# A change to a kernel

A Trainium2 kernel in Tile. Each change is traced through the code before it is run; then its result is given, and at the end why.

## The inputs

From the reference program:

~~~python
kernel_name = 'mk_gnn_preln_d2_gnn_r32_2545f6'
~~~

The reference program's inputs, by name, type and shape:

~~~text
x: float32 [3125, 64]
src: int32 [103125]
dst: int32 [103125]
edge_weight: float32 [103125]
node_vec: float32 [3125]
L0_gnn_w11: float32 [64, 64]
L0_gnn_b11: float32 [64]
L0_gnn_w12: float32 [64, 64]
L0_gnn_b12: float32 [64]
L0_gnn_w21: float32 [64, 128]
L0_gnn_b21: float32 [128]
L0_gnn_w22: float32 [128, 64]
L0_gnn_b22: float32 [64]
L0_gnn_w31: float32 [64, 64]
L0_gnn_b31: float32 [64]
L0_gnn_w32: float32 [64, 64]
L0_gnn_b32: float32 [64]
L1_gnn_init_w: float32 [64, 128]
L1_gnn_init_b: float32 [128]
L1_gnn_te_w1: float32 [128, 128]
L1_gnn_te_b1: float32 [128]
L1_gnn_te_w2: float32 [128, 128]
L1_gnn_te_b2: float32 [128]
L1_gnn_gat_w0: float32 [128, 256]
L1_gnn_att_src0: float32 [8, 32]
L1_gnn_att_dst0: float32 [8, 32]
L1_gnn_gat_b0: float32 [256]
L1_gnn_adj_w0: float32 [128, 256]
L1_gnn_adj_b0: float32 [256]
L1_gnn_bn_g0: float32 [256]
L1_gnn_bn_b0: float32 [256]
L1_gnn_gat_w1: float32 [256, 256]
L1_gnn_att_src1: float32 [8, 32]
L1_gnn_att_dst1: float32 [8, 32]
L1_gnn_gat_b1: float32 [256]
L1_gnn_adj_w1: float32 [256, 256]
L1_gnn_adj_b1: float32 [256]
L1_gnn_bn_g1: float32 [256]
L1_gnn_bn_b1: float32 [256]
L1_gnn_gat_w2: float32 [256, 128]
L1_gnn_att_src2: float32 [8, 16]
L1_gnn_att_dst2: float32 [8, 16]
L1_gnn_gat_b2: float32 [128]
L1_gnn_adj_w2: float32 [256, 128]
L1_gnn_adj_b2: float32 [128]
L1_gnn_bn_g2: float32 [128]
L1_gnn_bn_b2: float32 [128]
L1_gnn_out_w: float32 [128, 64]
L1_gnn_out_b: float32 [64]
~~~

## The kernel

This version passes the check below. Parts that the changes do not touch are left out, as marked.

~~~python
from contextlib import ExitStack
import math
import numpy as np
import concourse.bass as bass
import concourse.tile as tile
from concourse import mybir
from concourse._compat import with_exitstack
F32 = mybir.dt.float32
BF16 = mybir.dt.bfloat16
I32 = mybir.dt.int32
AF = mybir.ActivationFunctionType
ALU = mybir.AluOpType
AX = mybir.AxisListType
PSUM = bass.MemoryType.PSUM
ENG = mybir.EngineType
P = 128
N = 3125
E = 103125
NT = 25
Q = 125
NP = NT * P
D0 = 64
H = 8
LD = 128
GC = 4
GE = GC * P
J = 806
NG = (E + NT * (GE - 1)) // GE
NSLOT = NG * GE
BLK = 512
LN_EPS = 1e-5
BN_EPS = 1e-5
SLOPE = 0.2
GAP = 60.0
NEG = -1e30
CAPS = (64, 44, 42, 40, 39, 38, 37, 36, 36, 35, 34, 34, 33, 33, 32, 31, 31, 30, 30, 29, 28, 27, 26, 25, 23)
CMAX = max(CAPS)
NC = sum(CAPS)
BINS = CMAX + 1
MORE = (44, 24, 22, 21, 20, 19, 18, 17, 17, 16, 16, 15, 15, 14, 14, 13, 13, 13, 12, 11, 11, 10, 10, 8, 7)
RMAX = 48
SHIFT = 10
SG = 8
IN_BLOCKS = "a count of block starts, between 1 and 25, less 1"
def blocks():
    return [(c, min(BLK, NP - c)) for c in range(0, NP, BLK)]
class Base:
    def __init__(self, ctx, tc, ins, out):
        self.tc, self.nc, self.ins, self.out = tc, tc.nc, ins, out
        self.consts = ctx.enter_context(tc.tile_pool(name="consts", bufs=1))
        self.constants()
    def constants(self):
        nc, c = self.nc, self.consts
        self.diff = c.tile([P, P], I32, name="diff")
        nc.gpsimd.iota(self.diff, pattern=[[1, P]], base=0, channel_multiplier=-1)
        self.ident = c.tile([P, P], F32, name="ident")
        nc.vector.tensor_scalar(self.ident, self.diff, 0.0, None, op0=ALU.is_equal)
        self.after = c.tile([P, P], F32, name="after")
        nc.vector.tensor_scalar(self.after, self.diff, 0.0, None, op0=ALU.is_gt)
        self.ones = c.tile([P, P], F32, name="ones")
        nc.vector.memset(self.ones, 1.0)
        self.iota = c.tile([P, P], F32, name="iota")
        nc.gpsimd.iota(self.iota, pattern=[[1, P]], base=0, channel_multiplier=0, allow_small_or_imprecise_dtypes=True)
        self.x = c.tile([P, NT, D0], F32, name="x")
    def weight(self, pool, name, k=1):
        ap = self.ins[name]
        p = ap.shape[0] // k
        t = pool.tile([p, k, ap.shape[1]], F32, name=name)
        self.nc.sync.dma_start(t, ap.rearrange("(k p) f -> p k f", k=k))
        return t
    def column(self, pool, name, k=1):
        ap = self.ins[name]
        t = pool.tile([ap.shape[0] // k, k], F32, name=name)
        with self.nc.allow_non_contiguous_dma(reason="a vector, once"):
            self.nc.scalar.dma_start(t, ap.rearrange("(k p) -> p k", k=k))
        return t
    def row(self, pool, name):
        ap = self.ins[name]
        if len(ap.shape) == 2:
            ap = ap.rearrange("a b -> (a b)")
        t = pool.tile([P, ap.shape[0]], F32, name=name)
        self.nc.scalar.dma_start(t, ap.partition_broadcast(P))
        return t
    def load_x(self):
        nc, x = self.nc, self.ins["x"]
        full = N // P * P
        nc.vector.memset(self.x[:, NT - 1], 0.0)
        nc.scalar.dma_start(self.x[:, : NT - 1], x[:full].rearrange("(t p) d -> p t d", p=P))
        nc.scalar.dma_start(self.x[: N - full, NT - 1], x[full:])
    def norm_relu(self, pool):
        nc = self.nc
        wide = [P, NT, D0]
        m = pool.tile([P, NT], F32, name="ln_m")
        v = pool.tile([P, NT], F32, name="ln_v")
        sq = pool.tile(wide, F32, name="ln_sq")
        nc.vector.reduce_sum(m, self.x, axis=AX.X)
# ... lines 97 to 99 left out
        nc.vector.reduce_sum(v, sq, axis=AX.X)
# ... lines 101 to 105 left out
    def store_rows(self, table, rows, t0, t1):
        self.nc.sync.dma_start(table[t0 * P : t1 * P].rearrange("(t p) d -> p t d", p=P), rows[:, t0:t1])
    def mlp(self, io, acc, weights, F, last, t0, out):
# ... lines 109 to 112 left out
        p1 = ps.tile([F, BLK], F32, name="p1", tag="mm")
        nc.tensor.matmul(p1[:, :w], w1, acc, start=True, stop=True)
        h1 = io.tile([F, BLK], F32, name="gin_h1", bufs=2)
        nc.scalar.activation(h1[:, :w], p1[:, :w], AF.Relu, bias=b1)
        p2 = ps.tile([P, BLK // P, D0], F32, name="p2", tag="mm")
# ... lines 118 to 125 left out
    def embed(self, pool, io, xt):
# ... lines 127 to 129 left out
        b20 = pool.tile([P, 1], F32, name="b20")
        nc.vector.tensor_add(b20, b2, b0)
        wave = pool.tile([P, 2], F32, name="wave")
# ... lines 133 to 137 left out
        for c0, w in blocks():
            n = min(w, N - c0)
            t = io.tile([P, BLK], F32, name="em_t")
# ... lines 141 to 144 left out
            k = io.tile([P, BLK], F32, name="em_k")[:, :w]
# ... lines 146 to 151 left out
            p1 = ps.tile([P, BLK], F32, name="p1", tag="mm")
            nc.tensor.matmul(p1[:, :w], w1, k, start=True, stop=True)
            s = io.tile([P, BLK], F32, name="em_s")[:, :w]
            nc.scalar.activation(s, p1[:, :w], AF.Sigmoid, bias=b1)
            nc.vector.scalar_tensor_tensor(s, p1[:, :w], b1, s, op0=ALU.add, op1=ALU.mult)
            p2 = ps.tile([P, BLK], F32, name="p2", tag="mm")
            nc.tensor.matmul(p2[:, :w], w2, s, start=True, stop=True)
            nc.scalar.activation(xt[:, c0 : c0 + w], p2[:, :w], AF.Identity, bias=b20)
    def add_features(self, pool, io, xt):
        nc, ps = self.nc, self.ps
        w0 = self.weight(pool, "L1_gnn_init_w")[:, 0]
        for c0, w in blocks():
            ht = io.tile([D0, BLK], F32, name="ht")
            for i in range(w // P):
                pt = ps.tile([D0, P], F32, name="pt", tag="tr")
                nc.tensor.transpose(pt, self.h[:, c0 // P + i], self.ident)
                nc.scalar.copy(ht[:, i * P : (i + 1) * P], pt)
            p = ps.tile([P, BLK], F32, name="p1", tag="mm")
            nc.tensor.matmul(p[:, :w], w0, ht[:, :w], start=True, stop=True)
            nc.vector.tensor_add(xt[:, c0 : c0 + w], xt[:, c0 : c0 + w], p[:, :w])
    def lrelu(self, out, z):
        self.nc.vector.scalar_tensor_tensor(out, z, SLOPE, z, op0=ALU.mult, op1=ALU.max)
    def project(self, pool, io, layer, K, D, xt, xw, als, ald):
        nc, ps = self.nc, self.ps
        C = D // H
# ... lines 177 to 179 left out
        S = 5
        for t0 in range(0, NT, S):
            for t in range(t0, t0 + S):
                p = ps.tile([P, D], F32, name="pw", tag="mm")
# ... lines 184 to 186 left out
            for a, o in ((a_s, als), (a_d, ald)):
                m = io.tile([P, S, D], F32, name="am", bufs=2)
# ... lines 189 to 195 left out
    def close(self, pool, io, layer, K, D, xt, yt, parts, spare):
        nc, ps = self.nc, self.ps
        KO = D // P
# ... lines 199 to 201 left out
        bias = pool.tile([P, KO], F32, name="bias")
        nc.vector.tensor_add(bias, gb, ab)
        for c0, w in blocks():
            t0, n = c0 // P, w // P
            given = parts(t0, n)
            for ko in range(KO):
                f = slice(ko * P, (ko + 1) * P)
                p = ps.tile([P, BLK], F32, name="p1", tag="mm")
# ... lines 210 to 218 left out
        for ko in range(KO):
            y = yt[ko]
            st = pool.tile([P, 4], F32, name="st", bufs=2)
# ... lines 222 to 230 left out
            for c0, w in blocks():
                v = y[:, c0 : c0 + w]
                s = io.tile([P, BLK], F32, name="bn_s", bufs=2)[:, :w]
# ... lines 234 to 237 left out
    def finish(self, pool, io, xt):
# ... lines 239 to 241 left out
        for t0 in range(0, NT, 4):
            n = min(4, NT - t0)
            p = ps.tile([P, 4, D0], F32, name="p2", tag="mm")
# ... lines 245 to 253 left out
class General(Base):
    def __init__(self, base, ctx):
        self.__dict__.update(base.__dict__)
        c = ctx.enter_context(self.tc.tile_pool(name="general", bufs=1))
        self.ps = ctx.enter_context(self.tc.tile_pool(name="ps", bufs=2, space=PSUM))
        self.src = c.tile([P, NG * GC], I32, name="src")
        self.rec = c.tile([P, NG * GC, 4], F32, name="rec")
        self.bins = c.tile([1, NG], I32, name="bins")
        self.table = self.tc.dram_tile([NP, D0], F32, name="table")
    def order_edges(self):
        nc, tc, ps = self.nc, self.tc, self.ps
        rec_d = tc.dram_tile([NSLOT + P, 4], F32, name="rec_d")
        with tc.tile_pool(name="order", bufs=1) as sp:
# ... lines 267 to 271 left out
            def load(name, dt, fill):
                t, ap = sp.tile([P, J], dt, name=f"in_{name}"), self.ins[name]
                nc.vector.memset(t, fill)
                for a, b in ((0, 112), (112, 127)):
                    nc.sync.dma_start(t[a:b], ap[a * J : b * J].rearrange("(p j) -> p j", j=J))
                nc.sync.dma_start(t[127:128, : E - 127 * J], ap[127 * J :].rearrange("(p j) -> p j", p=1))
                return t
# ... lines 279 to 281 left out
            ti = sp.tile([P, J], I32, name="ti")
            tf = sp.tile([P, J], F32, name="tf")
            nc.vector.tensor_scalar(ti, dst, 7, None, op0=ALU.arith_shift_right)
            nc.vector.tensor_copy(tf, ti)
            oh = sp.tile([P, NT, J], BF16, name="oh")
            for b in range(NT):
                nc.vector.tensor_scalar(oh[:, b], tf, float(b), None, op0=ALU.is_equal)
            run = sp.tile([P, 1 + NT * J], F32, name="run")
# ... lines 290 to 294 left out
            r = sp.tile([P, J, 4], F32, name="r")
# ... lines 296 to 301 left out
            cnt = sp.tile([P, NT], F32, name="cnt")
            nc.vector.tensor_sub(cnt, run[:, J : 1 + NT * J : J], before)
            pp = ps.tile([P, 2, NT], F32, name="pp", tag="mm")
            nc.tensor.matmul(pp[:, 0], self.after, cnt, start=True, stop=True)
            nc.tensor.matmul(pp[:, 1], self.ones, cnt, start=True, stop=True)
            room_i = sp.tile([P, NT], I32, name="room_i")
            nc.vector.tensor_scalar(room_i, pp[:, 1], float(GE - 1), None, op0=ALU.add)
            nc.vector.tensor_scalar(room_i, room_i, 9, 9, op0=ALU.arith_shift_right, op1=ALU.logical_shift_left)
            room = sp.tile([P, NT], F32, name="room")
            nc.vector.tensor_copy(room, room_i)
            first = sp.tile([P, NT], F32, name="first")
# ... lines 313 to 315 left out
            base = sp.tile([P, NT], F32, name="base")
# ... lines 317 to 319 left out
            start = sp.tile([1, NG], F32, name="start")
            nc.gpsimd.iota(start, pattern=[[GE, NG]], base=0, channel_multiplier=0, allow_small_or_imprecise_dtypes=True)
            ge = sp.tile([1, NG, NT], BF16, name="ge")
# ... lines 323 to 325 left out
            nb = sp.tile([1, NG], F32, name="nb")
# ... lines 327 to 354 left out
    def gather(self, out, table, column, idx=None):
        idx = self.src if idx is None else idx
        self.nc.gpsimd.indirect_dma_start(
            out=out, out_offset=None, in_=table,
            in_offset=bass.IndirectOffsetOnAxis(ap=idx[:, column : column + 1], axis=0),
        )
    def block_of(self, g, *engines):
        return self.nc.values_load(
            self.bins[0:1, g : g + 1], engines=engines, min_val=0, max_val=NT - 1,
            skip_runtime_bounds_check_because=IN_BLOCKS,
        )
    def gin(self, pool, io, layer, last):
# ... lines 367 to 369 left out
        F = w1.shape[1]
        acc = pool.tile([D0, NT, P], F32, name="gin_acc", bufs=2)
        for t in range(NT):
            pt = ps.tile([D0, P], F32, name="pt", tag="tr")
            nc.tensor.transpose(pt, self.h[:, t], self.ident)
            nc.scalar.copy(acc[:, t], pt)
        for g in range(NG):
            rows = io.tile([P, GC, D0], F32, name="gin_rows", bufs=6)
            to = io.tile([P, GC, P], F32, name="gin_to", bufs=3)
            pa = ps.tile([D0, P], F32, name="pa", tag="agg")
# ... lines 380 to 394 left out
    def exact_max(self, pool, io, als_d, als, top):
        nc, tc, ps = self.nc, self.tc, self.ps
        nc.vector.tensor_copy(top, als)
        with tc.For_i(0, NG, 1) as g:
            idx = io.tile([P, GC], I32, name="gm_idx")
            loc = io.tile([P, GC], F32, name="gm_loc")
# ... lines 401 to 404 left out
            val = io.tile([P, GC, H], F32, name="gm_val")
            at = top[:, bass.ds(self.block_of_dynamic(g), 1), :]
            for c in range(GC):
                self.gather(val[:, c], als_d, c, idx)
                to = io.tile([P, P], F32, name="gm_to")
                nc.vector.tensor_scalar(to, self.iota, loc[:, c : c + 1], None, op0=ALU.is_equal)
                off = io.tile([P, P], F32, name="gm_off")
                nc.vector.tensor_scalar(off, to, -NEG, NEG, op0=ALU.mult, op1=ALU.add)
                best = io.tile([P, H], F32, name="gm_best")
                for h0 in range(0, H, 4):
                    pm = ps.tile([P, 4, P], F32, name="pm", tag="tr")
                    for i in range(4):
                        v = io.tile([P, P], F32, name="gm_v")
# ... lines 418 to 423 left out
    def block_of_dynamic(self, g):
        return self.nc.values_load(
            self.bins[0:1, bass.ds(g, 1)], engines=[ENG.DVE], min_val=0, max_val=NT - 1,
            skip_runtime_bounds_check_because=IN_BLOCKS,
        )
    def gat(self, pool, io, layer, K, D, xt, yt):
        nc, tc, ps = self.nc, self.tc, self.ps
        C, W, S = D // H, D + H, 5
        acc = pool.tile([P, NT, W], F32, name="acc")
        als = acc[:, :, D:W]
        bdm = pool.tile([P, NT, 2 * H], F32, name="bdm")
# ... lines 435 to 439 left out
        m8 = pool.tile([P, H], F32, name="m8")
        nc.vector.reduce_max(m8, als.rearrange("p t h -> p h t"), axis=AX.X)
        pt = ps.tile([P, P], F32, name="pt", tag="tr")
        nc.tensor.transpose(pt[:H], m8, self.ident)
        m1 = pool.tile([H, 1], F32, name="m1")
        nc.vector.reduce_max(m1, pt[:H], axis=AX.X)
        pt = ps.tile([P, H], F32, name="pt", tag="tr")
        nc.tensor.transpose(pt, m1.to_broadcast([H, P]), self.ident[:H, :H])
        nc.vector.tensor_copy(m8, pt)
        own = pool.tile([P, NT, H], F32, name="own")
        z = pool.tile([P, NT, H], F32, name="z")
# ... lines 451 to 455 left out
        far = pool.tile([P, 1], F32, name="far")
        nc.vector.reduce_max(far, z, axis=AX.XY)
        pt = ps.tile([1, P], F32, name="pt", tag="tr")
        nc.tensor.transpose(pt, far, self.ident)
        nc.vector.reduce_max(far[:1], pt, axis=AX.X)
        flag = pool.tile([1, 1], I32, name="flag")
# ... lines 462 to 475 left out
        for g in range(NG):
            rows = io.tile([P, GC, W], F32, name="rows", bufs=4)
            for c in range(GC):
                self.gather(rows[:, c], tab, g * GC + c)
            to = io.tile([P, GC, P], F32, name="to", bufs=3)
# ... lines 481 to 484 left out
            pt = ps.tile([P, GC, P], F32, name="pto", tag="tr")
            for c in range(GC):
                nc.tensor.transpose(pt[:, c], to[:, c], self.ident)
            tt = io.tile([P, GC, P], F32, name="tt", bufs=2)
            nc.scalar.copy(tt, pt)
            pl = ps.tile([P, GC, 2 * H], F32, name="pl", tag="lg")
# ... lines 491 to 493 left out
            l = io.tile([P, GC, H], F32, name="l", bufs=2)
# ... lines 495 to 498 left out
            msg = io.tile([P, GC, W], F32, name="msg", bufs=2)
            nc.scalar.activation(msg[:, :, D:], l, AF.Exp)
            pa = ps.tile([P, W], F32, name="pa", tag="agg")
# ... lines 502 to 510 left out
        def parts(t0, n):
            a = acc[:, t0 : t0 + n, :D].rearrange("p t (h c) -> p t h c", c=C)
            nc.vector.tensor_tensor(a, a, own[:, t0 : t0 + n, :, None].to_broadcast([P, n, H, C]), op=ALU.mult)
            return [acc[:, t0 : t0 + n, :D]]
        self.close(pool, io, layer, K, D, xt, yt, parts, acc)
class Fast(Base):
    def __init__(self, base, ctx):
        self.__dict__.update(base.__dict__)
        self.keep = ctx.enter_context(self.tc.tile_pool(name="keep", bufs=1))
        self.node = self.keep.tile([P, NT, 4], I32, name="node")
        self.place = self.keep.tile([P, NT], I32, name="place")
        self.flag = self.keep.tile([1, 1], I32, name="flag")
        self.bad = self.keep.tile([P, 8], F32, name="bad")
        self.edges = self.tc.dram_tile([P * J + P, 2], F32, name="edges")
        self.adj = self.tc.dram_tile([NP * NP + NC * P, 1], F32, name="adj")
        self.hot = self.tc.dram_tile([NT, Q, NP], BF16, name="hot")
        self.adj_rows = self.adj[: NP * NP].rearrange("(s d) f -> s (d f)", d=NP)
    def search(self):
        nc, tc = self.nc, self.tc
        with tc.tile_pool(name="search", bufs=1) as sp, tc.tile_pool(name="search_ps", bufs=1, space=PSUM) as ps:
            def load(name, dt, fill):
                t, ap = sp.tile([P, J], dt, name=f"in_{name}"), self.ins[name]
                nc.vector.memset(t, fill)
                for a, b in ((0, 112), (112, 127)):
                    nc.sync.dma_start(t[a:b], ap[a * J : b * J].rearrange("(p j) -> p j", j=J))
                nc.sync.dma_start(t[127:128, : E - 127 * J], ap[127 * J :].rearrange("(p j) -> p j", p=1))
                return t
            zero = sp.tile([P, NP], F32, name="zero")
            nc.gpsimd.memset(zero, 0.0)
            dst = load("dst", I32, 1 << 20)
            d = sp.tile([P, J], F32, name="d")
# ... lines 542 to 545 left out
            both = sp.tile([P, J + 1, 2], F32, name="both")
# ... lines 547 to 554 left out
            step = sp.tile([P, J], F32, name="step")
            nc.vector.tensor_sub(step[:, 1:], d[:, : J - 1], d[:, 1:])
            nc.vector.reduce_max(bad[:, 0:1], step[:, 1:], axis=AX.X)
            ends = sp.tile([P, 2, P], F32, name="ends")
            for i, j in enumerate((0, J - 1)):
                pt = ps.tile([P, P], F32, name="pt", bufs=2)
# ... lines 561 to 563 left out
            over = sp.tile([P, P - 1], F32, name="over")
            nc.vector.tensor_sub(over, lasts[:, : P - 1], firsts[:, 1:])
            nc.vector.reduce_max(bad[:, 1:2], over, axis=AX.X)
            n = sp.tile([P, NT], F32, name="n")
            nc.gpsimd.iota(n, pattern=[[P, NT]], base=0, channel_multiplier=1, allow_small_or_imprecise_dtypes=True)
            under = sp.tile([P, NT, P], F32, name="under")
# ... lines 570 to 572 left out
            row = sp.tile([P, NT], F32, name="row")
            nc.vector.reduce_sum(row, under, axis=AX.X)
            nc.vector.tensor_scalar(row, row, -1.0, 0.0, op0=ALU.add, op1=ALU.max)
            rowi = sp.tile([P, NT], I32, name="rowi")
            nc.vector.tensor_copy(rowi, row)
            start = sp.tile([P, NT + 1], F32, name="start")
            nc.vector.memset(start[:, NT:], float(E))
            cnt = sp.tile([P, NT], F32, name="cnt")
            for t in range(NT):
                r = sp.tile([P, J], F32, name="r", bufs=6)
# ... lines 583 to 589 left out
            shift = sp.tile([P, 2, P], F32, name="shift")
            nc.vector.tensor_scalar(shift[:, 0], self.diff, -1.0, None, op0=ALU.is_equal)
            nc.vector.tensor_scalar(shift[:, 1], self.diff, float(P - 1), None, op0=ALU.is_equal)
            nx = ps.tile([P, NT], F32, name="nx")
            nc.tensor.matmul(nx, shift[:, 0], start[:, :NT], start=True, stop=False)
            nc.tensor.matmul(nx, shift[:, 1], start[:, 1:], start=False, stop=True)
            deg = sp.tile([P, NT], F32, name="deg")
# ... lines 597 to 605 left out
    def rank(self, sp, ps, count, caps, bad):
        nc = self.nc
        bins = sp.tile([P, BINS], F32, name="bins")
        nc.gpsimd.iota(bins, pattern=[[-1, BINS]], base=CMAX, channel_multiplier=0, allow_small_or_imprecise_dtypes=True)
        oh = sp.tile([P, BINS, NT], F32, name="oh")
# ... lines 611 to 614 left out
        ahead = sp.tile([P, BINS * NT], F32, name="ahead")
        tot = sp.tile([P, BINS * NT], F32, name="tot")
        for c0 in range(0, BINS * NT, BLK):
            w = min(BLK, BINS * NT - c0)
            for lhs, o in ((self.after, ahead), (self.ones, tot)):
                pp = ps.tile([P, BLK], F32, name="pp", tag="pp", bufs=2)
                nc.tensor.matmul(pp[:, :w], lhs, flat[:, c0 : c0 + w], start=True, stop=True)
                nc.scalar.copy(o[:, c0 : c0 + w], pp[:, :w])
        run = sp.tile([P, BINS * NT], F32, name="run")
# ... lines 624 to 626 left out
        most = sp.tile([P, BINS], F32, name="most")
# ... lines 628 to 632 left out
        nc.vector.reduce_max(bad, most, axis=AX.X)
# ... lines 634 to 636 left out
        pl = sp.tile([P, NT], F32, name="pl")
        nc.vector.reduce_sum(pl, run.rearrange("p (d t) -> p t d", t=NT), axis=AX.X)
        nc.vector.tensor_copy(self.place, pl)
    def slots(self):
        nc, tc = self.nc, self.tc
        keep = self.keep
        self.perm = keep.tile([P, NT], I32, name="perm")
        self.idx = keep.tile([P, NT, RMAX], I32, name="idx")
        self.lane = keep.tile([P, NT, NT], F32, name="lane")
        self.void = keep.tile([P, NT, NT + 1], F32, name="void")
        self.none = keep.tile([1, 256 + H], F32, name="none")
        self.celli = keep.tile([P, NC], I32, name="celli")
        self.val = keep.tile([P, NC], F32, name="val")
        self.identb = keep.tile([P, P], BF16, name="identb")
# ... lines 651 to 656 left out
        with tc.tile_pool(name="slots", bufs=1) as sp, tc.tile_pool(name="slots_ps", bufs=1, space=PSUM) as ps:
            under = [sp.tile([P, NT, CMAX], F32, name=f"under{i}") for i in range(2)]
            self.scatter(by_place, [(self.node[:, t], self.place[:, t : t + 1]) for t in range(NT)])
            node = sp.tile([P, NT, 4], I32, name="node_at")
            nc.sync.dma_start(node, by_place.rearrange("(t p) f -> p t f", p=P))
            nodei = sp.tile([P, NT], I32, name="nodei")
            nc.vector.tensor_copy(nodei, node[:, :, 0])
            at = sp.tile([P, NT], I32, name="at")
            nc.vector.tensor_scalar(at, node[:, :, 1], 2.0, None, op0=ALU.mult)
            deg = sp.tile([P, NT], F32, name="deg_at")
            nc.vector.tensor_copy(deg, node[:, :, 2])
            k = sp.tile([P, CMAX], F32, name="k")
            nc.gpsimd.iota(k, pattern=[[1, CMAX]], base=0, channel_multiplier=0, allow_small_or_imprecise_dtypes=True)
            sw = sp.tile([P, NC, 2], F32, name="sw")
            taken = sp.tile([P, NC], F32, name="taken")
# ... lines 672 to 678 left out
            src = sp.tile([P, NC], F32, name="src")
            nc.vector.scalar_tensor_tensor(src, sw[:, :, 0], -float(NP), taken, op0=ALU.add, op1=ALU.mult)
            wgt = sp.tile([P, NC], F32, name="wgt")
            nc.vector.tensor_tensor(wgt, sw[:, :, 1], taken, op=ALU.mult)
            nodef = sp.tile([P, NT], F32, name="nodef")
            nc.vector.tensor_copy(nodef, node[:, :, 0])
            spare = sp.tile([P, NC], F32, name="spare")
# ... lines 686 to 688 left out
            cell = sp.tile([P, NC], F32, name="cell")
# ... lines 690 to 696 left out
            src_p = ps.tile([P, NC], F32, name="src_p")
            nc.scalar.copy(src_p, src)
            wgt_p = ps.tile([P, NC + CMAX], F32, name="wgt_p")
            nc.scalar.copy(wgt_p[:, :NC], wgt)
            order = sp.tile([P, CMAX], F32, name="order")
# ... lines 702 to 704 left out
            def weigh(t):
                n, c = CAPS[t], spans[t]
                wide = [P, n, n]
                same, part = (
                    sp.tile([P, CMAX * CMAX], F32, name=m, bufs=b)[:, : n * n].rearrange("p (i j) -> p i j", j=n)
                    for m, b in (("same", 2), ("part", 1))
                )
                nc.vector.tensor_tensor(
                    same, src[:, c, None].to_broadcast(wide), src_p[:, None, c].to_broadcast(wide), op=ALU.is_equal
                )
                nc.vector.tensor_tensor(part, same, order_p[:, None, :n].to_broadcast(wide), op=ALU.mult)
                again = sp.tile([P, CMAX], F32, name="again", bufs=2)[:, :n]
                nc.vector.reduce_max(again, part, axis=AX.X)
                nc.vector.tensor_tensor(again, again, order_p[:, :n], op=ALU.is_equal)
                nc.vector.tensor_tensor(again, again, taken[:, c], op=ALU.mult)
                nc.vector.tensor_tensor(again, again, cell[:, c], op=ALU.mult)
                nc.vector.tensor_tensor(celli[:, c], again, spare[:, c], op=ALU.add)
                nc.vector.tensor_tensor(same, same, wgt_p[:, None, c].to_broadcast(wide), op=ALU.mult)
                nc.vector.reduce_sum(val[:, c], same, axis=AX.X)
            def put(t):
                for q in range(spans[t].start, spans[t].stop):
                    self.scatter(self.adj, [(val[:, q : q + 1], celli[:, q : q + 1])], "adj")
# ... lines 727 to 729 left out
            key = sp.tile([P, NC], F32, name="key")
            slot = sp.tile([P, NC], F32, name="slot")
            nc.gpsimd.iota(slot, pattern=[[1, NC]], base=0, channel_multiplier=0, allow_small_or_imprecise_dtypes=True)
            ends = sp.tile([P, NT], F32, name="ends")
# ... lines 734 to 738 left out
            key_p = ps.tile([P, NC], F32, name="key_p")
            nc.scalar.copy(key_p, key)
            NF = (NT + 7) // 8 * 8
            tops = sp.tile([P, NT, NF], F32, name="tops")
            nc.vector.memset(tops, -1.0)
            more = sp.tile([P, NT], F32, name="more")
            row = sp.tile([P, NT, RMAX + 1], F32, name="row")
            nc.vector.memset(row, 0.0)
            nc.vector.tensor_copy(row[:, :, RMAX], nodef)
            for t, c in enumerate(spans):
                n = CAPS[t]
                wide = [P, NT, n]
# ... lines 751 to 754 left out
                nc.vector.tensor_tensor(u, u, key_p[:, None, c].to_broadcast(wide), op=ALU.mult)
                nc.vector.reduce_max(tops[:, t, :NT], u, axis=AX.X)
            for t, c in enumerate(spans):
                for i in range(0, NF, 8):
                    nc.vector.match_replace(key[:, c], tops[:, t, i : i + 8], key[:, c], 0.0)
                left = sp.tile([P, CMAX], F32, name="left", bufs=2)[:, : CAPS[t]]
# ... lines 761 to 767 left out
            worst = sp.tile([P, 2], F32, name="worst")
            nc.vector.reduce_max(worst[:, 0:1], self.bad[:, :5], axis=AX.X)
            pt = ps.tile([1, P], F32, name="pt1", tag="pp", bufs=2)
            nc.tensor.transpose(pt, worst[:, 0:1], self.ident)
            nc.vector.reduce_max(worst[:1, 1:2], pt, axis=AX.X)
            nc.vector.tensor_scalar(self.flag, worst[:1, 1:2], 0.0, None, op0=ALU.is_le)
            for t in range(3, NT):
# ... lines 775 to 783 left out
            lanes = sp.tile([P, NT, NF], F32, name="lanes")[:Q]
            nc.sync.dma_start(lanes, tops_d[:N].rearrange("(t p) f -> p t f", p=Q))
            rows = sp.tile([P, NT, RMAX + 1], F32, name="rows_at")
            nc.sync.dma_start(rows, rows_d.rearrange("(t p) f -> p t f", p=P))
            int_ = sp.tile([P, NT, RMAX], I32, name="int")
            block = sp.tile([P, NT], F32, name="block")
            nc.gpsimd.iota(block, pattern=[[Q, NT]], base=1, channel_multiplier=0, allow_small_or_imprecise_dtypes=True)
            lane, void = self.lane[:Q], self.void[:Q]
            nc.vector.tensor_copy(int_[:Q, :, :NT], lanes[:, :, :NT])
# ... lines 793 to 800 left out
            src = sp.tile([P, NT, RMAX], F32, name="src_at")
            nc.vector.tensor_copy(src, int_)
            off = sp.tile([P, NT, RMAX], F32, name="off")
            nc.vector.tensor_scalar(off, src, 0.0, float(N + 1), op0=ALU.is_equal, op1=ALU.mult)
            nc.vector.scalar_tensor_tensor(self.idx, src, -1.0, off, op0=ALU.add, op1=ALU.add)
    def hots(self, pool, ps):
        nc = self.nc
        by_srcs = [pool.tile([P, NT, P], BF16, name=f"by_src{i}")[:Q] for i in range(2)]
        for a in by_srcs:
            nc.gpsimd.memset(a[:, :, Q:], 0.0)
        iota = ps.tile([P, P], F32, name="iota_p", bufs=1)
        nc.scalar.copy(iota, self.iota)
        for t in range(NT):
            oh = pool.tile([P, NT, P], BF16, name="oh", bufs=2)[:Q, :, :Q]
# ... lines 815 to 820 left out
            for s0 in range(0, NT, 8):
                n = min(8, NT - s0)
                pt = ps.tile([P, 8, P], BF16, name="pt", tag="mm")
                for i in range(n):
                    nc.tensor.transpose(pt[:Q, i, :Q], oh[:, s0 + i], self.identb[:Q, :Q])
                nc.scalar.copy(by_src[:, s0 : s0 + n, :Q], pt[:Q, :n, :Q])
            nc.sync.dma_start(self.hot[t], by_src.rearrange("p s d -> p (s d)"))
    def scatter(self, table, rows, group="place"):
        for row, idx in rows:
            st = self.nc.gpsimd.indirect_dma_start(
                out=table, out_offset=bass.IndirectOffsetOnAxis(ap=idx, axis=0), in_=row, in_offset=None
            )
            if group:
                self.tc.declare_no_dep(st.ins, group=group, reason="each has a row of its own")
                self.tc.add_to_no_dep_group(group, st.ins)
    def fetch(self, out, table, idx):
        self.nc.gpsimd.indirect_dma_start(
            out=out, out_offset=None, in_=table, in_offset=bass.IndirectOffsetOnAxis(ap=idx, axis=0)
        )
    def gin(self, pool, io, layer, last, h, out):
        nc, ps, L = self.nc, self.ps, f"L0_gnn_%s{layer}%d"
        ap = self.ins[L % ("w", 1)]
        F = ap.shape[1]
        w1 = pool.tile([2 * D0, F], F32, name=f"gin_w{layer}")
# ... lines 845 to 848 left out
        for t0, t1 in ((0, 8), (8, 16), (16, NT)):
            n = (t1 - t0) * P
            pa = ps.tile([2 * D0, 3, BLK], F32, name="pa", tag="gin").rearrange("p b c -> p (b c)")
            cols = [(c, min(BLK, n - c)) for c in range(0, n, BLK)]
            for s0 in range(0, NT, 2):
                two = range(s0, min(s0 + 2, NT))
                tiles = []
                for s in two:
                    a = io.tile([P, 9 * P], F32, name="adj_t", bufs=8)
                    nc.sync.dma_start(a[:, :n], self.adj_rows[s * P : (s + 1) * P, t0 * P : t1 * P])
                    tiles.append(a)
                for c, w in cols:
                    for i, s in enumerate(two):
                        nc.tensor.matmul(
                            pa[i * D0 : (i + 1) * D0, c : c + w], h[:, s], tiles[i][:, c : c + w], start=s0 == 0,
                            stop=s0 + i >= NT - 2 and i == 1,
                        )
            for t in range(t0, t1):
                c = (t - t0) * P
                nc.tensor.matmul(
                    pa[:D0, c : c + P], h[:, t], self.ident, start=False, stop=(c + P) % BLK == 0 or t == t1 - 1
                )
            for c, w in cols:
                acc = io.tile([2 * D0, BLK], F32, name="gin_acc", bufs=2)
                nc.scalar.copy(acc[:, :w], pa[:, c : c + w])
                self.mlp(io, acc[:, :w], (w1, w2, b1, b2), F, last, t0 + c // P, out)
    def gat(self, layer, K, D, xt, yt):
        nc, tc = self.nc, self.tc
        C, W, KO = D // H, D + H, D // P
# ... lines 878 to 883 left out
        with ExitStack() as ctx:
            pool = ctx.enter_context(tc.tile_pool(name=f"gat{layer}", bufs=1))
            split = [pool.tile([P, NT, W], BF16, name=f"split{i}")[:Q] for i in range(3)]
            ald = pool.tile([P, NT, H], F32, name="ald")[:Q]
            stat = pool.tile([P, NT, 2 * H], F32, name="stat")[:Q]
            back = pool.tile([P, NT, 2 * H], F32, name="back")[:Q]
            gb, ab, bg, bb = (self.column(pool, name(n), KO) for n in ("gat_b", "adj_b", "bn_g", "bn_b"))
            bias = pool.tile([P, KO], F32, name="bias")
# ... lines 892 to 894 left out
            with tc.tile_pool(name=f"gat_a{layer}", bufs=2) as ap, tc.tile_pool(
                name=f"gat_ps_a{layer}", bufs=3, space=PSUM
            ) as ps:
                gw = ap.tile([P, K, W + H], F32, name="gw", bufs=1)
# ... lines 899 to 901 left out
                for i, n in enumerate(("att_src", "att_dst")):
                    a = self.row(ap, name(n))
                    m = ap.tile([P, K, D], F32, name="am")
# ... lines 905 to 908 left out
                S = 5
                for t0 in range(0, NT, S):
                    row = ap.tile([P, S, W], F32, name="row")[:Q]
                    for t in range(t0, t0 + S):
                        p = ps.tile([P, BLK], F32, name="pw", tag="mm")[:Q, : W + H]
# ... lines 914 to 920 left out
                    left = ap.tile([P, S, W], F32, name="left", bufs=1)[:Q]
# ... lines 922 to 925 left out
                for c0, w in blocks():
                    for ko in range(KO):
                        p = ps.tile([P, BLK], F32, name="p1", tag="mm")
# ... lines 929 to 933 left out
                        d = ap.tile([P, BLK], F32, name="dense")
                        nc.scalar.activation(d[:, :w], p[:, :w], AF.Identity, bias=bias[:, ko : ko + 1])
                        nc.sync.dma_start(dense[ko, :, c0 : c0 + w], d[:, :w])
            with tc.tile_pool(name=f"gat_sum{layer}", bufs=2) as io, tc.tile_pool(
# ... lines 938 to 940 left out
            with tc.tile_pool(name=f"gat_io{layer}", bufs=2) as io, tc.tile_pool(
# ... lines 942 to 944 left out
    def add_edges(self, io, ps, layer, D, xt, yt, split, ald, stat, tab, ald_d, res, more):
        nc = self.nc
        C, W = D // H, D + H
        HALF = NT // 2
        NS = NT + 1
        two = xt[0].bitcast(BF16)
        hot = [two[:, :NP], two[:, NP:], io.tile([P, NP], BF16, name="hot", bufs=1)]
        tiles = [a[:Q, : HALF * W].rearrange("p (s w) -> p s w", w=W) for a in (xt[1], yt[0], yt[1])]
        def load(t):
            nc.sync.dma_start(hot[t % 3][:Q], self.hot[t])
        def gather(t, s0, n, rows):
            for i in range(0, n, 2):
                g = ps.tile([P, 2, BLK], F32, name="g", tag="g", bufs=2)
                for j in range(2):
                    s = s0 + i + j
                    one = hot[t % 3][:Q, s * P : s * P + Q] if s < NT else self.identb[:Q, :Q]
                    for k, a in enumerate(split):
                        nc.tensor.matmul(g[:Q, j, :W], one, a[:, t if s == NT else s], start=k == 0, stop=k == 2)
                nc.scalar.copy(rows[:, i : i + 2], g[:Q, :, :W])
        def parts(t):
            last = io.tile([P, 2, W], F32, name="last")[:Q]
            return [(0, HALF, tiles[2 * t % 3]), (HALF, HALF, tiles[(2 * t + 1) % 3]), (2 * HALF, 2, last)]
        def logits(name, n, rows=P):
            a = ps.tile([P, BLK], F32, name=name, tag=name)[:rows]
            half = BLK // 2
            e = a[:, BLK - n * H :] if n * H > half else a[:, half : half + n * H]
            l = io.tile([P, n * H], F32, name=f"l{name}", bufs=1)[:rows] if n * H > half else a[:, : n * H]
            return (v.rearrange("p (k h) -> p k h", h=H) for v in (l, e))
        def bend(l, n):
            z = io.tile([P, RMAX, H], F32, name="z")[: l.shape[0], :n]
            nc.vector.tensor_scalar(z, l, SLOPE, None, op0=ALU.mult)
            nc.vector.tensor_tensor(l, l, z, op=ALU.max)
        def weigh(t, now):
            l, e = logits("le1", NS, Q)
            wide = [Q, NS, H]
            for s0, n, rows in now:
                nc.vector.tensor_tensor(
                    l[:, s0 : s0 + n], rows[:, :, D:], ald[:, t, None, :].to_broadcast([Q, n, H]), op=ALU.add
                )
            nc.vector.tensor_tensor(l, l, self.void[:Q, t, :, None].to_broadcast(wide), op=ALU.add)
            bend(l, NS)
            self.exps(l, e, stat[:, t])
            return e
        def times(rows, e, s0, n):
            r = rows[:, :n, :D].rearrange("p k (h c) -> p k h c", c=C)
            nc.vector.tensor_tensor(r, r, e[:, s0 : s0 + n, :, None].to_broadcast([*r.shape[:3], C]), op=ALU.mult)
        def add_part(pa, e, s0, n, rows):
            times(rows, e, s0, n)
            m = n // 2 if s0 == 0 else n
            if m < n:
                nc.vector.tensor_add(rows[:, :m, :D], rows[:, :m, :D], rows[:, m:n, :D])
            for j in range(m):
                nc.tensor.matmul(
                    pa, self.ident[:Q, :Q], rows[:, j, :D], start=s0 + j == 0, stop=s0 + n == NS and j == m - 1
                )
        late = []
        def others(t):
            at = io.tile([P, H], F32, name="at", bufs=3)
            self.fetch(at, ald_d, self.perm[:, t : t + 1])
            groups = []
            for k0 in range(0, MORE[t], SG):
                rows = io.tile([P, SG, W], F32, name="rows", bufs=MORE[0] // SG + 1)
                n = min(SG, MORE[t] - k0)
                for k in range(n):
                    self.fetch(rows[:, k], tab, self.idx[:, t, k0 + k : k0 + k + 1])
                groups.append((rows, k0, n))
            if len(late) > 1:
                self.scatter(*late.pop(0))
            return at, groups
        def add_others(t, at, groups):
            l, e = logits("le2", MORE[t])
            for rows, k0, n in groups:
                nc.vector.tensor_tensor(
                    l[:, k0 : k0 + n], rows[:, :n, D:], at[:, None, :].to_broadcast([P, n, H]), op=ALU.add
                )
            bend(l, MORE[t])
            o = io.tile([P, D + 2 * H], F32, name="o2", bufs=4)
            self.exps(l, e, o[:, D:])
            pa = ps.tile([P, D], F32, name="pa2", tag="pa2")
            for rows, k0, n in groups:
                times(rows, e, k0, n)
                for k in range(n):
                    nc.tensor.matmul(pa, self.ident, rows[:, k, :D], start=k0 + k == 0, stop=k0 + k == MORE[t] - 1)
            nc.scalar.copy(o[:, :D], pa)
            late.append((more, [(o, self.perm[:, t : t + 1])], None))
        due = [sum(MORE[: t + 1]) + 2 * (t + 1) for t in range(NT)]
        done = 0
        load(0)
        load(1)
# ... lines 1034 to 1037 left out
        for t in range(NT):
            ahead = t + 1 < NT
            if t + 2 < NT:
                load(t + 2)
            nxt = parts(t + 1) if ahead else []
            pa = ps.tile([P, D], F32, name="pa1", tag="pa1")[:Q]
            for i in range(3):
                if ahead:
                    gather(t + 1, *nxt[i])
                add_part(pa, e, *now[i])
            o = io.tile([P, D], F32, name="o1")[:Q]
            nc.scalar.copy(o, pa)
            nc.scalar.dma_start(res[t * Q : (t + 1) * Q], o)
            while done < NT and due[done] <= t * due[-1] / NT:
                add_others(done, *others(done))
                done += 1
            if ahead:
                now, e = nxt, weigh(t + 1, nxt)
        while done < NT:
            add_others(done, *others(done))
            done += 1
        for a in late:
            self.scatter(*a)
    def exps(self, l, e, stat):
        nc = self.nc
        den, top = stat[:, :H], stat[:, H:]
        nc.vector.reduce_max(top, l.rearrange("p k h -> p h k"), axis=AX.X)
        nc.vector.tensor_tensor(l, l, top[:, None, :].to_broadcast(l.shape), op=ALU.subtract)
        nc.scalar.activation(e, l, AF.Exp)
        nc.vector.reduce_sum(den, e.rearrange("p k h -> p h k"), axis=AX.X)
    def close_rows(self, pool, io, ps, D, yt, stat, back, dense, res, more, bg, bb, spare):
        nc = self.nc
        C, KO = D // H, D // P
# ... lines 1071 to 1073 left out
        m = pool.tile([P, NT, H], F32, name="m")[:Q]
# ... lines 1075 to 1084 left out
        sums = pool.tile([P, KO, 8], F32, name="sums")
        for b, t0 in enumerate(range(0, NT, 4)):
# ... lines 1087 to 1089 left out
            for name, part, s in (("got1", res, top1), ("got2", more, top2)):
                a = io.tile([P, 4, D], F32, name=name)[:Q]
                nc.sync.dma_start(a[:, :n], part[:, t0 : t0 + n, :D])
                v = a[:, :n].rearrange("p t (h c) -> p t h c", c=C)
                nc.vector.tensor_tensor(v, v, s[:, t0 : t0 + n, :, None].to_broadcast([Q, n, H, C]), op=ALU.mult)
                given.append(a)
            for ko in range(KO):
                f = slice(ko * P, (ko + 1) * P)
                d = io.tile([P, BLK], F32, name="dense", bufs=4)
                nc.sync.dma_start(d[:, :w], dense[ko, :, c0 : c0 + w])
                p = ps.tile([P, BLK], F32, name="p1", tag="mm")
                for i in range(n):
                    for j, a in enumerate(given):
                        nc.tensor.matmul(
                            p[:, i * Q : (i + 1) * Q], a[:, i, f], self.ident[:Q, :Q], start=j == 0, stop=j == 1
                        )
                nc.vector.tensor_tensor(d[:, :w], d[:, :w], p[:, :w], op=ALU.add)
                nc.scalar.activation(yt[ko][:, c0 : c0 + w], d[:, :w], AF.Identity, accum_out=sums[:, ko, b : b + 1])
        for ko in range(KO):
            y = yt[ko]
            st = pool.tile([P, 4], F32, name="st", bufs=2)
            sq = spare[:, :N]
            nc.vector.reduce_sum(st[:, 0:1], sums[:, ko, : b + 1], axis=AX.X)
            nc.vector.tensor_scalar(st[:, 0:1], st[:, 0:1], 1.0 / N, None, op0=ALU.mult)
            nc.vector.tensor_scalar(y[:, :N], y[:, :N], st[:, 0:1], None, op0=ALU.subtract)
# ... lines 1115 to 1119 left out
            for c0, w in blocks():
                w = min(w, N - c0)
                v = y[:, c0 : c0 + w]
                s = io.tile([P, BLK], F32, name="bn_s", bufs=2)[:, :w]
# ... lines 1124 to 1127 left out
GATS = ((1, 256), (2, 256), (2, 128))
def features(tc, ctx, k):
    pool = ctx.enter_context(tc.tile_pool(name="xts", bufs=1))
    k.h = pool.tile([P, NT, D0], F32, name="h")
    return [[pool.tile([P, NP], F32, name=f"xt{i}{j}") for j in range(2)] for i in range(2)]
def gats(tc, k, xts):
    tc.nc.vector.memset(xts[0][0][:, N:], 0.0)
    cur, nxt = xts
    for layer, (K, D) in enumerate(GATS):
        with tc.tile_pool(name=f"gat{layer}", bufs=1) as gp, tc.tile_pool(name=f"gat_io{layer}", bufs=2) as io:
            k.gat(gp, io, layer, K, D, cur, nxt)
        cur, nxt = nxt, cur
    with tc.tile_pool(name="end", bufs=1) as gp:
        k.finish(gp, gp, cur[0])
@with_exitstack
def general(ctx: ExitStack, tc: tile.TileContext, base):
# ... lines 1144 to 1146 left out
    with tc.tile_pool(name="gin", bufs=1) as gp, tc.tile_pool(name="gin_io", bufs=2) as io:
# ... lines 1148 to 1156 left out
def fast(ctx: ExitStack, tc: tile.TileContext, k):
    pool = ctx.enter_context(tc.tile_pool(name="xts", bufs=1))
    cur, nxt = ([pool.tile([P, NP], F32, name=f"xt{i}{j}") for j in range(2)] for i in range(2))
    with tc.tile_pool(name="fgin", bufs=1) as gp, tc.tile_pool(name="fgin_io", bufs=2) as io:
        h = [gp.tile([P, NT, D0], F32, name=f"h{i}") for i in range(2)]
        with tc.tile_pool(name="hots_ps", bufs=3, space=PSUM) as k.ps:
# ... lines 1163 to 1165 left out
            with tc.tile_pool(name="hots", bufs=1) as hp:
                k.hots(hp, k.ps)
        tc.no_sync_barrier()
        with tc.tile_pool(name="fgin_ps", bufs=2, space=PSUM) as k.ps:
# ... lines 1170 to 1174 left out
        with tc.tile_pool(name="fadd_ps", bufs=2, space=PSUM) as k.ps:
            k.add_features(gp, gp, cur[0])
    tc.nc.vector.memset(cur[0][:, N:], 0.0)
    for layer, (K, D) in enumerate(GATS):
        k.gat(layer, K, D, cur, nxt)
        cur, nxt = nxt, cur
    with tc.tile_pool(name="end", bufs=1) as gp, tc.tile_pool(name="end_ps", bufs=2, space=PSUM) as k.ps:
# ... lines 1182 to 1196 left out
def kernel(**inputs):
# ... lines 1198 to 1207 left out
    ins = {
        n[3:]: nc.dram_tensor(n, a.shape, mybir.dt.from_np(a.dtype), kind="ExternalInput").ap() for n, a in arrays.items()
    }
    out = nc.dram_tensor("out_0", [N, D0], F32, kind="ExternalOutput").ap()
# ... lines 1212 to 1216 left out
~~~

## The check

Each version is built for the chip and then run in the instruction-level simulator with its race detector on. The run must end, and the outputs must be finite and agree with the reference within bounds. A version can fail by a data race, a semaphore race, a deadlock, NaN or inf, wrong values, a read of memory that it has not written, or a refusal by the build. The simulator fills memory that was never written with NaN and refuses most reads of bytes that still belong to an earlier tile. Tile gives a tile its slot at its first write; tiles of one tag take their slots in the order in which the code first writes them, while other ready work may be reordered; a deadlock over slots is found when the kernel is built.

## Change 1, to the kernel above

~~~diff
--- before.py
+++ after.py
@@ -807,7 +807,7 @@
         nc = self.nc
         by_srcs = [pool.tile([P, NT, P], BF16, name=f"by_src{i}")[:Q] for i in range(2)]
         for a in by_srcs:
-            nc.gpsimd.memset(a[:, :, Q:], 0.0)
+            nc.vector.memset(a[:, :, Q:], 0.0)
         iota = ps.tile([P, P], F32, name="iota_p", bufs=1)
         nc.scalar.copy(iota, self.iota)
         for t in range(NT):
@@ -990,12 +990,15 @@
             nc.vector.tensor_tensor(r, r, e[:, s0 : s0 + n, :, None].to_broadcast([*r.shape[:3], C]), op=ALU.mult)
         def add_part(pa, e, s0, n, rows):
             times(rows, e, s0, n)
-            m = n // 2 if s0 == 0 else n
-            if m < n:
-                nc.vector.tensor_add(rows[:, :m, :D], rows[:, :m, :D], rows[:, m:n, :D])
-            for j in range(m):
+            m = (n, n // 2, 0)[s0 // HALF]
+            add = [rows[:, j, :D] for j in range(m, n)]
+            if m:
+                acc = io.tile([P, D], F32, name="acc")[:Q]
+                nc.vector.reduce_sum(acc, rows[:, :m, :D].rearrange("p k d -> p d k"), axis=AX.X)
+                add.append(acc)
+            for j, a in enumerate(add):
                 nc.tensor.matmul(
-                    pa, self.ident[:Q, :Q], rows[:, j, :D], start=s0 + j == 0, stop=s0 + n == NS and j == m - 1
+                    pa, self.ident[:Q, :Q], a, start=s0 + j == 0, stop=s0 + n == NS and j == len(add) - 1
                 )
         late = []
         def others(t):
@@ -1011,7 +1014,7 @@
             if len(late) > 1:
                 self.scatter(*late.pop(0))
             return at, groups
-        def add_others(t, at, groups):
+        def weigh_others(t, at, groups):
             l, e = logits("le2", MORE[t])
             for rows, k0, n in groups:
                 nc.vector.tensor_tensor(
@@ -1020,11 +1023,15 @@
             bend(l, MORE[t])
             o = io.tile([P, D + 2 * H], F32, name="o2", bufs=4)
             self.exps(l, e, o[:, D:])
+            return t, groups, e, o
+        def add_others(t, groups, e, o):
             pa = ps.tile([P, D], F32, name="pa2", tag="pa2")
             for rows, k0, n in groups:
                 times(rows, e, k0, n)
                 for k in range(n):
                     nc.tensor.matmul(pa, self.ident, rows[:, k, :D], start=k0 + k == 0, stop=k0 + k == MORE[t] - 1)
+            return t, o, pa
+        def end_others(t, o, pa):
             nc.scalar.copy(o[:, :D], pa)
             late.append((more, [(o, self.perm[:, t : t + 1])], None))
         due = [sum(MORE[: t + 1]) + 2 * (t + 1) for t in range(NT)]
@@ -1044,17 +1051,22 @@
             for i in range(3):
                 if ahead:
                     gather(t + 1, *nxt[i])
+                if i == 2:
+                    weighed = []
+                    while done < NT and due[done] <= t * due[-1] / NT:
+                        weighed.append(weigh_others(done, *others(done)))
+                        done += 1
                 add_part(pa, e, *now[i])
             o = io.tile([P, D], F32, name="o1")[:Q]
             nc.scalar.copy(o, pa)
             nc.scalar.dma_start(res[t * Q : (t + 1) * Q], o)
-            while done < NT and due[done] <= t * due[-1] / NT:
-                add_others(done, *others(done))
-                done += 1
+            added = [add_others(*a) for a in weighed]
             if ahead:
                 now, e = nxt, weigh(t + 1, nxt)
+            for a in added:
+                end_others(*a)
         while done < NT:
-            add_others(done, *others(done))
+            end_others(*add_others(*weigh_others(done, *others(done))))
             done += 1
         for a in late:
             self.scatter(*a)
~~~

### Trace

1. The diff in order.
 - `hots`: the zero memset of `a[:, :, Q:]` moves from GpSimd to the Vector engine; BF16, [125, 25, 3].
 - `add_part`: the in-place halving add on `rows` goes. A new tile `acc` ([P, D] F32, from `io`) takes a `reduce_sum`; the matmul list into `pa1` becomes `add`.
 - `add_others` splits into `weigh_others` (le2, z, o2), `add_others` (rows, pa2) and `end_others` (copy into o2, `late`).
 - Main loop: `weigh_others` goes before the third `add_part`, `add_others` after the `o1` store, `end_others` after `weigh(t + 1)`. The tail loop chains the three.

2. Memset. The start is 125 elements, 250 bytes, a multiple of the element size. Columns 125..127 are disjoint from the later `nc.scalar.copy(by_src[:, s0 : s0 + n, :Q], ...)`, and the store of `by_src` reads both. These are tracked tile accesses, so Tile places the semaphores whichever engine writes. Legal and ordered.

3. `add_part` indices. HALF = 12, NS = 26, so the parts are (0,12), (12,12), (24,2). `s0 // HALF` is 0, 1, 2, and m is 12, 6, 0.
 - First part: `add` starts empty, then holds `acc`; j = 0, `start` is true; 0+12 is not 26, so no stop.
 - Second: rows 6..11, then `acc`, seven matmuls; s0 + j is 12..18, no start, no stop.
 - Third: rows 0, 1, no `acc`; stop at j = 1 because 24+2 = 26.
 All 26 rows are counted once. One start comes first, as the Trainium skill's PSUM page requires of an accumulation group, and each output covers the same D columns.

4. Is the reduction right? `rows[:, :m, :D]` viewed "p d k" has k innermost with step W; AX.X sums k, giving [125, D], the shape of `acc`. The partition axis is untouched. Both sides are F32 in SBUF. Only partitions 0..124 of `acc` are written, and only those are read through the same `[:Q]` view. `times` writes the rows first. The values agree up to rounding.

5. Reuse of the borrowed halves. At t = 0 `now` uses tiles 0 and 1, `nxt` uses 2 and 0. `gather(1)` into tile 0 comes at i = 1, after `add_part` of tile 0 at i = 0. The new `reduce_sum` reads tile 0 and is a tracked reader, so the copy in `gather` waits for it. Third part: `last` has its own slots. Closed.

6. Space. `acc` costs 1,024 bytes at D = 256, 2,048 with the two buffers of `gat_io`. Visible large pieces: xts 51,200; split 39,600; rows 6 × 8,448 = 50,688; keep and consts near 28,000; hot 6,400; the other `io` tiles near 15,000; stat, back, ald 4,000. That is about 195,000 of roughly 212,992 usable bytes, a margin well above 2 KiB.

7. How often do two tiles get weighed at one t? `due` is 46, 72, 96, 119, 141, 162, 182, ..., 290, 306, 322, ..., 381, 394, 407, 419, 431, 441, 450. The threshold is 18t.
 - t = 0..2: none. t = 3: 54 takes 0. t = 4: 72 takes 1. t = 5: 90 takes none.
 - t = 17: 306 takes 12 and 13. t = 22: 396 takes 18 and 19. t = 24: 432 takes 21 and 22; the tail takes 23 and 24.
 So doubles exist, and the new code weighs both before adding either.

8. Do the `rows` slots suffice? There are 44 // 8 + 1 = 6. Tile 0 alone uses 6 groups. At t = 17, MORE 15 and 14 give 2 + 2; at t = 22, 12 and 11 give 2 + 2; at t = 24, 2 + 2. Each fits in 6.

9. Does `le2` deadlock? The pool line is left out, but `g` is two banks with bufs 2, four banks; le1, le2, pa1, pa2 share the other four, so one buffer each. At t = 17 the first write of le2(13) needs le2(12) released, whose last reader is `times` in `add_others(12)`, later in the code. For a cycle, `times(12)` would have to depend on something behind le2(13). It reads `e` of 12 and rows of 12, both complete without 13; its matmuls need pa2(12), freed by the copy of 11. No data edge leads to 13. Other ready work may be placed ahead of the blocked first write, so a schedule exists: times(12), release, then le2(13).

10. `pa2` at the same trip. pa2(13) needs the copy in `end_others(12)`, which stands after `weigh(18)` in the code. By its data that copy needs only the matmuls of 12 and o2(12), and `weigh(18)` does not need pa2(13). Again a delay rather than a cycle.

11. `o2` with 4 slots. Before t = 17 `late` holds 10, 11. others(12) pops 10; others(13) finds length 1 and pops nothing; afterwards `late` is [11, 12, 13]. o2(14) takes the slot of o2(10), already scattered. At t = 22 `late` is [15, 16, 17]; the two calls pop 15 and 16; o2(18) needs 14 and o2(19) needs 15, both scattered earlier. At t = 24 the pops are 18 and 19; o2(22) needs 18. In the tail 20 and 21 go, and o2(24) needs 20. Every needed scatter precedes its reuse, and its data copy precedes the scatter.

12. Names and le1. `weighed` is reset at i == 2 on every trip. The tuples `(t, groups, e, o)` and `(t, o, pa)` match the parameters. The loop's own `e` is read by the third `add_part` and rebound only at `weigh(t + 1)`. Helper locals do not leak. For t = 24, `ahead` is false, and `weighed` is still processed.

13. PSUM operands: `times` has one PSUM input (`e`) and one SBUF input; `exps` likewise with `top` in SBUF. Separate tags mean separate banks, and Tile serializes engines on the same bank. No collision appears.

14. Weighing. Arithmetic, indices and orders close. The riskiest new access is the first write of le2(13) at t = 17 with one bank, closed by `times(rows, e, k0, n)` of tile 12, which depends on nothing behind it. What remains is the possibility that the scheduler cannot place later work around that blocked write, which would be a build-time deadlock. The forecast is a pass.

Verdict before the run: it passes the check (chance of passing: 66 in 100).

### Result

The version deadlocked.

~~~text
DeadlockException: Deadlock detected!
Tile rows_11537 (needed by I-11540, InstDMACopy from kernel.py::837) is waiting for a slot of tag 'rows' (without tag= or offset=, a tile's tag is its name) of pool 'gat_sum0' (bufs=6); all of that tag's slots are held by rows_11018, rows_11043, rows_11083, rows_11108, rows_11318, rows_11343.
Tile le2_11127 (needed by I-11128, InstTensorTensor from kernel.py::1020) is waiting for a slot of tag 'le2' (without tag= or offset=, a tile's tag is its name) of pool 'gat_ps_sum0' (bufs=1); all of that tag's slots are held by le2_11068.
If the tiles on a line above must be live at the same time, raise bufs= for their tag or give some of them another tag.
  line 1224, in kernel: with tile.TileContext(nc) as tc:
~~~

## Trying a fix

`le2` has bufs=1. By the spacing of the numbers, le2_11068 is likely tile 12 and le2_11127 tile 13, both taken at t = 17, where due[12] = 290 and due[13] = 306 are within 18 × 17 = 306. `weighed.append(...)` writes le2 of 13 before `add_others` issues `times` of 12, the last reader of le2_11068. I-11128 waits for that release; the build did not get past it by reordering, contrary to step 9. The line on rows_11537 follows: two groups each of 12, 13 and likely 14 fill all six slots, none finished. One repair is to put tile 12's `times` ahead of tile 13's first le2 write. A second bank is not there: `g` takes four, and le1, le2, pa1, pa2 likely the rest. The same line serves the doubles at t = 22 and 24.

~~~diff
--- before.py
+++ after.py
@@ -1055,5 +1055,7 @@
                     weighed = []
                     while done < NT and due[done] <= t * due[-1] / NT:
-                        weighed.append(weigh_others(done, *others(done)))
+                        for a in weighed:
+                            end_others(*add_others(*a))
+                        weighed = [weigh_others(done, *others(done))]
                         done += 1
                 add_part(pa, e, *now[i])
~~~

At most one tile stays weighed across the third `add_part`, so each le2 and pa2 has its last reader in the code before the next first write. `late` returns to at most two entries before each call, within o2's four slots; rows need no more than before. No space is added. At t = 17 pa2 of 12 fills while pa1 is open, in another bank. Left over is the deferred copy after `weigh`, not proven past this build error. Chance of passing: 83 in 100.

The patched version passed the check.

The run confirms that finishing one tile before opening the next removes the deadlock; the patched version was not run on a chip. The patch cures the fault. It gives up the deferred add and copy for the first tile of each double; single tiles and the second of each double keep them. `pa2` was reordered by the same hunk, so it is not shown that its old order was safe. The try called it likely that le1, le2, pa1 and pa2 fill the other banks. The message bears it out: it gives bufs=1 for `le2`, and none of these four tiles sets a `bufs` of its own, so each takes one bank and, with the four of `g`, all eight are used.

## Why change 1 failed

Before the change, `add_others(done, *others(done))` ran `times` of one tile before `logits` of the next, so the holder's last read always preceded the next first write in the code. Why the build did not place `times` ahead of the waiting write is not named by the message; under that written order no Vector work passes it.

On a chip. The build stops while the instructions are being ordered, so no program exists and nothing reaches a chip.

The trace in hindsight. Step 9 found the exact place and closed it wrongly: "Other ready work may be placed ahead of the blocked first write, so a schedule exists". It looked for a data dependence only, and assumed that the builder would move `times` of tile 12 ahead of a blocked Vector write that the code puts first. Freedom to reorder ready work does not hold under `tc.manual_schedule()`, where each engine issues in the order written.

Step 10 closed `pa2` by the same reasoning: `added = [add_others(*a) for a in weighed]` precedes every `end_others`, which holds the copy out of `pa2`. Whether that would deadlock by itself was not run; the patched version no longer has the overlap.

Step 8 counted rows within one trip. With le2 stuck, the groups of a later trip join the held ones. Step 14 named the scheduling risk as remaining and still forecast a pass. The counts of doubles in step 7 hold. Step 6 names `gat_io` as the pool of `acc`; the message puts `rows`, which comes from the same `io`, in `gat_sum0`. That pool also has bufs=2, so the 2,048 bytes stand.

To carry over. When a change splits a per-tile helper into stages and runs one stage for several tiles, count for each tag how many tiles are opened before the code's last read of the first, and compare with `bufs`. Under `tc.manual_schedule()`, where each engine issues in the order written, do not count on the builder to move that read ahead of a waiting write on the same engine.
